# A change to a kernel

A Trainium2 kernel in raw Bass. Each change is traced through the code before it is run; then its result is given, and at the end why.

## The inputs

The reference program's inputs, by name, type and shape:

~~~text
x: float32 [128, 32, 512]
cond_128: float32 [128, 128]
fside_S_0: float32 [32]
L0_cond_weight: float32 [32, 8, 9]
L0_cond_c_weight: float32 [32, 128]
L0_ffn_base_W: float32 [512, 512]
L0_ffn_base_b: float32 [512]
L0_ffn_router_W: float32 [15, 512]
L0_ffn_router_b: float32 [15]
L0_ffn_A: float32 [8, 16, 512]
L0_ffn_B: float32 [8, 512, 16]
L0_ffn_expert_map: int32 [15]
~~~

## The kernel

This version passes the check below. Lines that stand in the diff are not repeated here, as marked.

~~~python
from contextlib import ExitStack
import concourse.bass as bass
from concourse import mybir
F32 = mybir.dt.float32
F32R = mybir.dt.float32r
I32 = mybir.dt.int32
ALU = mybir.AluOpType
ACT = mybir.ActivationFunctionType
AX_X = mybir.AxisListType.X
P = 128
N, C, L = 128, 32, 512
TAPS, GROUPS, PAD = 9, 4, 4
E, R = 8, 16
ROUTES = 2 * E - 1
TOP = E
LORA_SCALE = 32.0 / 16.0
# ... lines 17 to 26 stand in the diff
def build(nc, x_blocks, x_rows, conv_w, cond_t, cond_w, conv_b, base_w, base_b, down_w, router_b,
          up_w, expert_map, out):
    ctx = ExitStack()
    with ctx:
        def sb(name, shape, dt=F32):
            return ctx.enter_context(nc.sbuf_tensor(name, shape, dt))
        def pb(name, shape):
# ... lines 34 to 50 stand in the diff
        up_lo = sb("up_lo", [P, L], F32R)
        map_i = sb("map_i", [P, ROUTES], I32)
# ... lines 53 to 63 stand in the diff
        exps = [sb(f"exps{i}", [P, ROUTES]) for i in range(2)]
        total = [sb(f"total{i}", [P, 1]) for i in range(2)]
        inv = [sb(f"inv{i}", [P, 1]) for i in range(2)]
        rest = [sb(f"rest{i}", [P, ROUTES]) for i in range(2)]
        chosen = [sb(f"chosen{i}", [P, ROUTES]) for i in range(2)]
        weight = [sb(f"weight{i}", [P, ROUTES]) for i in range(2)]
        spread = [sb(f"spread{i}", [P, E, ROUTES]) for i in range(2)]
        expert_w = [sb(f"expert_w{i}", [P, E]) for i in range(2)]
# ... lines 72 to 82 stand in the diff
        down_in = sem("down_in")
# ... lines 84 to 93 stand in the diff
        up_lo_ready = sem("up_lo_ready")
# ... lines 95 to 105 stand in the diff
        logits_ready = sem("logits_ready")
        top_ready = sem("top_ready")
        shifted_ready = sem("shifted_ready")
        exps_ready = sem("exps_ready")
        inv_ready = sem("inv_ready")
        rest_ready = sem("rest_ready")
        chosen_ready = sem("chosen_ready")
        weight_ready = sem("weight_ready")
        spread_ready = sem("spread_ready")
        expert_w_ready = sem("expert_w_ready")
        hw_ready = sem("hw_ready")
        hwt_done = sem("hwt_done")
        hw_hi_ready = sem("hw_hi_ready")
        hw_lo_ready = sem("hw_lo_ready")
# ... lines 120 to 159 stand in the diff
                        .then_inc(stored[(k - 1) % XRING], 16)
                if up_to_tile(t, TILES - 3):
# ... lines 162 to 168 stand in the diff
                .then_inc(stored[(TILES - 1) % XRING], 16)
            for i in range(XRING):
# ... lines 171 to 212 stand in the diff
        def _(pool):
            nc.gpsimd.memset(ident[:, :], 0.0).then_inc(ident_zeroed, 1)
            pool.wait_ge(ident_zeroed, 1)
# ... lines 216 to 289 stand in the diff
                nc.tensor.matmul(out_ps[k % 2][:, :], hw_hi[k % 2][:, :], up_lo[:, :],
                                 start=False, stop=False)
                pe.wait_ge(hw_lo_ready, t + 1)
                nc.tensor.matmul(out_ps[k % 2][:, :], hw_lo[k % 2][:, :], up_hi[:, :],
                                 start=False, stop=True).then_inc(out_done, 1)
# ... lines 295 to 316 stand in the diff
                nc.vector.tensor_tensor(xr[k][:, :], out_ps[k % 2][:, :], xr[k][:, :], ALU.add)\
                    .then_inc(out_added, 1)
            def add_router_b(t, k):
# ... lines 320 to 325 stand in the diff
                dve.wait_ge(top_ready, t + 1)
                nc.vector.tensor_scalar(shifted[i][:, :], logits[i][:, :], top[i][:, 0:1], None,
                                        ALU.subtract).then_inc(shifted_ready, 1)
                nc.vector.match_replace(rest[i][:, :], top[i][:, :], logits[i][:, :], LOWEST)\
                    .then_inc(rest_ready, 1)
                dve.wait_ge(rest_ready, t + 1)
                nc.vector.tensor_tensor(chosen[i][:, :], rest[i][:, :], logits[i][:, :],
                                        ALU.not_equal).then_inc(chosen_ready, 1)
                dve.wait_ge(exps_ready, t + 1)
                nc.vector.reciprocal(inv[i][:, :], total[i][:, :]).then_inc(inv_ready, 1)
                dve.wait_ge(chosen_ready, t + 1)
                dve.wait_ge(inv_ready, t + 1)
                nc.vector.scalar_tensor_tensor(out=weight[i][:, :], in0=exps[i][:, :],
                                               scalar=inv[i][:, 0:1], in1=chosen[i][:, :],
                                               op0=ALU.mult, op1=ALU.mult).then_inc(weight_ready, 1)
                dve.wait_ge(weight_ready, t + 1)
                nc.vector.tensor_tensor(spread[i][:, :, :], is_expert[:, :, :],
                                        weight[i][:, :].unsqueeze(1).to_broadcast([P, E, ROUTES]),
                                        ALU.mult).then_inc(spread_ready, 1)
# ... lines 345 to 386 stand in the diff
           L0_ffn_router_W, L0_ffn_router_b, L0_ffn_A, L0_ffn_B, L0_ffn_expert_map):
# ... lines 388 to 418 stand in the diff
        "router_b": L0_ffn_router_b,
        "up_w": np.asarray(L0_ffn_B).transpose(0, 2, 1).reshape(E * R, L),
        "expert_map": L0_ffn_expert_map,
    }
    nc = bacc.Bacc("TRN2", target_bir_lowering=False, num_devices=1)
    arrays, args = {}, []
    for name, a in given.items():
        a = np.ascontiguousarray(a)
        arrays[name] = a
        args.append(nc.dram_tensor(name, a.shape, mybir.dt.from_np(a.dtype), kind="ExternalInput").ap())
    out = nc.dram_tensor("out", (TILES, P, L), F32, kind="ExternalOutput").ap()
    build(nc, *args, out)
    r = run_bass_kernel_spmd(nc, [arrays], core_ids=[0])
    return r.results[0]["out"].reshape(N, C, L)
~~~

## The check

Each version is built for the chip and then run in the instruction-level simulator with its race detector on. The run must end, and the outputs must be finite and agree with the reference within bounds. A version can fail by a data race, a semaphore race, a deadlock, NaN or inf, wrong values, a read of memory that it has not written, or a refusal by the build. The simulator fills memory that was never written with NaN and refuses most reads of bytes that still belong to an earlier tile. The race detector takes semaphore waits and drains, with what follows from them, as order. Queue order serves between TensorE's matmuls and transposes, except in the row-tile case below; on another engine it does not order a compute instruction's write after an earlier compute instruction's read, whatever the distance. It also counts as data races, when nothing orders them, two engines on one PSUM bank and 32-partition quadrant, reads included; two matmuls from different row tiles of one tiling mode into one bank and quadrant; and two Pool instructions in which different Q7 cores both read or both write the same 16 partitions, the cores being counted from each operand's start partition. A wait on an engine's compute instruction covers its earlier compute instructions. Most reads of SBUF or PSUM bytes last written under another tensor's name are refused, padding included.

## Change 1, to the kernel above

~~~diff
--- before.py
+++ after.py
@@ -17,10 +17,14 @@
 LOWEST = -3.0e38
 Q = P // C
 TILES = N // Q
-PH = P // C
-M = L // PH
-BLOCKS = 3
-MP = M + 2
+HALVES = 2
+CH = C // HALVES
+PAIR = 2 * Q
+BP = P // CH
+M = L // BP
+MI = M + 1
+BLOCKS = 2
+RUNS = BP // 2
 HL = E * R + ROUTES
 XRING = 4
 UNROLL = 4
@@ -34,17 +38,18 @@
             return ctx.enter_context(nc.psum_tensor(name, shape, F32))
         def sem(name):
             return ctx.enter_context(nc.semaphore(name))
-        conv_sb = sb("conv_sb", [P, BLOCKS, PH * C])
+        conv_sb = sb("conv_sb", [P, HALVES, BLOCKS, P])
+        conv_hi = sb("conv_hi", [P, HALVES, BLOCKS, P], F32R)
+        conv_lo = sb("conv_lo", [P, HALVES, BLOCKS, P], F32R)
         cond_t_sb = sb("cond_t_sb", [P, N])
-        cond_w_sb = sb("cond_w_sb", [P, C])
-        conv_b_sb = sb("conv_b_sb", [P, C])
-        ctx_nc = sb("ctx_nc", [P, C])
-        ctx_all = sb("ctx_all", [P, N * C])
-        base_sb = sb("base_sb", [P, PH, L])
-        base_hi = sb("base_hi", [P, PH, L], F32R)
-        base_lo = sb("base_lo", [P, PH, L], F32R)
+        cond_w_sb = sb("cond_w_sb", [P, HALVES, P])
+        conv_b_sb = sb("conv_b_sb", [P, HALVES])
+        cond_sb = sb("cond_sb", [P, HALVES, N])
+        base_sb = sb("base_sb", [P, RUNS, L])
+        base_hi = sb("base_hi", [P, RUNS, L], F32R)
+        base_lo = sb("base_lo", [P, RUNS, L], F32R)
         base_b_sb = sb("base_b_sb", [P, L])
-        down_sb = sb("down_sb", [P, PH, HL])
+        down_sb = sb("down_sb", [P, RUNS, HL])
         router_b_sb = sb("router_b_sb", [P, ROUTES])
         up_sb = sb("up_sb", [P, L])
         up_hi = sb("up_hi", [P, L], F32R)
@@ -53,11 +58,14 @@
         map_f = sb("map_f", [P, ROUTES])
         is_expert = sb("is_expert", [P, E, ROUTES])
         ident = sb("ident", [P, P])
-        xb = [sb(f"xb{i}", [P, Q, MP]) for i in range(XRING)]
+        x_in = [sb(f"x_in{i}", [P, HALVES, PAIR, MI]) for i in range(2)]
+        x_hi = [sb(f"x_hi{i}", [P, HALVES, PAIR, MI], F32R) for i in range(2)]
+        x_lo = [sb(f"x_lo{i}", [P, HALVES, PAIR, MI], F32R) for i in range(2)]
+        y_rows = [sb(f"y_rows{i}", [P, HALVES, PAIR, M]) for i in range(2)]
         xr = [sb(f"xr{i}", [P, L]) for i in range(XRING)]
-        y = [sb(f"y{i}", [P, PH, Q, C]) for i in range(2)]
-        y_hi = [sb(f"y_hi{i}", [P, PH, P], F32R) for i in range(2)]
-        y_lo = [sb(f"y_lo{i}", [P, PH, P], F32R) for i in range(2)]
+        y = [sb(f"y{i}", [P, RUNS, P]) for i in range(2)]
+        y_hi = [sb(f"y_hi{i}", [P, RUNS, P], F32R) for i in range(2)]
+        y_lo = [sb(f"y_lo{i}", [P, RUNS, P], F32R) for i in range(2)]
         logits = [sb(f"logits{i}", [P, ROUTES]) for i in range(2)]
         top = [sb(f"top{i}", [P, TOP]) for i in range(2)]
         shifted = [sb(f"shifted{i}", [P, ROUTES]) for i in range(2)]
@@ -72,11 +80,12 @@
         hw = [sb(f"hw{i}", [P, E * R]) for i in range(2)]
         hw_hi = [sb(f"hw_hi{i}", [P, P], F32R) for i in range(2)]
         hw_lo = [sb(f"hw_lo{i}", [P, P], F32R) for i in range(2)]
-        conv_ps = [pb(f"conv_ps{i}", [P, Q, PH, C]) for i in range(2)]
+        conv_ps = [pb(f"conv_ps{h}", [P, PAIR, M]) for h in range(HALVES)]
+        turn_ps = pb("turn_ps", [P, Q // 2, HALVES, BP, CH])
         down_ps = [pb(f"down_ps{i}", [P, 512]) for i in range(2)]
-        hwt_ps = [pb(f"hwt_ps{i}", [P, 512]) for i in range(2)]
+        hwt_ps = pb("hwt_ps", [P, 512])
         out_ps = [pb(f"out_ps{i}", [P, L]) for i in range(2)]
-        ctx_ps = hwt_ps[0][:, 0:C]
+        cond_ps = down_ps[1][:, 0:HALVES * N].rearrange("p (h n) -> p h n", h=HALVES)
         conv_w_in = sem("conv_w_in")
         cond_in = sem("cond_in")
         base_in = sem("base_in")
@@ -84,10 +93,11 @@
         up_in = sem("up_in")
         base_b_in = sem("base_b_in")
         router_in = sem("router_in")
-        ctx_summed = sem("ctx_summed")
-        ctx_biased = sem("ctx_biased")
-        ctx_stored = sem("ctx_stored")
-        ctx_in = sem("ctx_in")
+        conv_hi_ready = sem("conv_hi_ready")
+        conv_lo_ready = sem("conv_lo_ready")
+        x_lo_first = sem("x_lo_first")
+        cond_summed = sem("cond_summed")
+        cond_biased = sem("cond_biased")
         base_hi_ready = sem("base_hi_ready")
         base_lo_ready = sem("base_lo_ready")
         up_hi_ready = sem("up_hi_ready")
@@ -95,11 +105,16 @@
         map_ready = sem("map_ready")
         ident_zeroed = sem("ident_zeroed")
         ident_ready = sem("ident_ready")
-        xb_in = [sem(f"xb_in{i}") for i in range(XRING)]
-        xr_in = [sem(f"xr_in{i}") for i in range(XRING)]
+        x_loaded = [sem(f"x_loaded{i}") for i in range(2)]
+        xr_loaded = [sem(f"xr_loaded{i}") for i in range(XRING)]
         stored = [sem(f"stored{i}") for i in range(XRING)]
+        x_hi_ready = sem("x_hi_ready")
+        x_lo_ready = sem("x_lo_ready")
         conv_done = sem("conv_done")
-        y_ready = sem("y_ready")
+        y_rows_ready = sem("y_rows_ready")
+        turned = sem("turned")
+        y_even_ready = sem("y_even_ready")
+        y_odd_ready = sem("y_odd_ready")
         y_hi_ready = sem("y_hi_ready")
         y_lo_ready = sem("y_lo_ready")
         down_done = sem("down_done")
@@ -120,40 +135,44 @@
         out_done = sem("out_done")
         xr_biased = sem("xr_biased")
         out_added = sem("out_added")
-        ctx_dram = nc.dram_tensor("ctx_dram", (N, C), F32, kind="Internal").ap()
         def each_step(eng, step):
-            for t in range(-1, UNROLL):
-                step(t, t % UNROLL)
-            with eng.Fori(1, TILES // UNROLL - 1) as group:
+            for t in range(-2, UNROLL):
+                step(t, t % UNROLL, t // 2)
+            with eng.Fori(1, TILES // UNROLL - 2) as group:
                 for k in range(UNROLL):
-                    step(group * UNROLL + k, k)
-            for t in range(TILES - UNROLL, TILES):
-                step(t, t % UNROLL)
+                    step(group * UNROLL + k, k, group * (UNROLL // 2) + k // 2)
+            for t in range(TILES - 2 * UNROLL, TILES):
+                step(t, t % UNROLL, t // 2)
         def from_tile(t, least):
             return not isinstance(t, int) or t >= least
         def up_to_tile(t, most):
             return not isinstance(t, int) or t <= most
+        def copy_turned(copy, t, k, j, ready):
+            for low in range(2):
+                src = turn_ps[j * M:(j + 1) * M, :, :, low * RUNS:(low + 1) * RUNS, :]
+                dst = y[k % 2][low * M:(low + 1) * M, :, j * (P // 2):(j + 1) * (P // 2)]
+                copy(dst.rearrange("m r (a o) -> m a r o", o=CH),
+                     src.rearrange("m a h r o -> m (a h) r o")).then_inc(ready, 1)
         block = ctx.enter_context(nc.Block())
         @block.sync
         def _(sync):
-            sync.dma_start(conv_sb[:, :, :], conv_w).then_inc(conv_w_in, 16)
-            sync.dma_start(xb[0][:, :, :], x_blocks[0]).then_inc(xb_in[0], 16)
-            sync.dma_start(down_sb[:, :, :], down_w).then_inc(down_in, 16)
-            for h in range(2):
-                rows = slice(h * PH // 2, (h + 1) * PH // 2)
-                sync.dma_start(base_sb[:, rows, :], base_w[:, rows, :]).then_inc(base_in, 16)
-            sync.dma_start(xb[1][:, :, :], x_blocks[1]).then_inc(xb_in[1], 16)
+            for h in range(HALVES):
+                sync.dma_start(x_in[0][:, h, :, :], x_blocks[0, :, h, :, :]).then_inc(x_loaded[0], 16)
+            for r in range(RUNS):
+                sync.dma_start(base_sb[:, r, :], base_w[:, r, :]).then_inc(base_in, 16)
+            sync.dma_start(x_in[1][:, :, :, :], x_blocks[1]).then_inc(x_loaded[1], 16)
             sync.dma_start(up_sb[:, :], up_w).then_inc(up_in, 16)
-            sync.dma_start(xr[0][:, :], x_rows[0]).then_inc(xr_in[0], 16)
-            for t in range(2, XRING):
-                sync.dma_start(xb[t][:, :, :], x_blocks[t]).then_inc(xb_in[t], 16)
-            sync.dma_start(xr[1][:, :], x_rows[1]).then_inc(xr_in[1], 16)
-            def step(t, k):
+            sync.dma_start(xr[0][:, :], x_rows[0]).then_inc(xr_loaded[0], 16)
+            sync.dma_start(xr[1][:, :], x_rows[1]).then_inc(xr_loaded[1], 16)
+            sync.wait_ge(x_lo_first, HALVES)
+            sync.dma_start(x_in[0][:, :, :, :], x_blocks[2]).then_inc(x_loaded[0], 16)
+            def step(t, k, p):
+                if k % 2 == 0 and up_to_tile(t, TILES - 10):
+                    sync.wait_ge(x_lo_ready, p + 2)
+                    sync.dma_start(x_in[k // 2][:, :, :, :], x_blocks[p + 4])\
+                        .then_inc(x_loaded[k // 2], 16)
                 if not from_tile(t, 0):
                     return
-                if up_to_tile(t, TILES - 1 - XRING):
-                    sync.wait_ge(conv_done, t + 1)
-                    sync.dma_start(xb[k][:, :, :], x_blocks[t + XRING]).then_inc(xb_in[k], 16)
                 if from_tile(t, 1):
                     sync.wait_ge(out_added, t)
                     sync.dma_start(out[t - 1], xr[(k - 1) % XRING][:, :])\
@@ -162,7 +181,7 @@
                     if from_tile(t, 2):
                         sync.wait_ge(stored[(k - 2) % XRING], (t - 2 - (k - 2) % XRING) * 4 + 16)
                     sync.dma_start(xr[(k + 2) % XRING][:, :], x_rows[t + 2])\
-                        .then_inc(xr_in[(k + 2) % XRING], 16)
+                        .then_inc(xr_loaded[(k + 2) % XRING], 16)
             each_step(sync, step)
             sync.wait_ge(out_added, TILES)
             sync.dma_start(out[TILES - 1], xr[(TILES - 1) % XRING][:, :])\
@@ -171,42 +190,57 @@
                 sync.wait_ge(stored[i], 16 * (TILES // XRING))
         @block.scalar
         def _(act):
+            act.dma_start(conv_sb[:, :, :, :], conv_w).then_inc(conv_w_in, 16)
             act.dma_start(cond_t_sb[:, :], cond_t).then_inc(cond_in, 16)
-            act.dma_start(cond_w_sb[:, :], cond_w).then_inc(cond_in, 16)
-            act.dma_start(conv_b_sb[:, :], conv_b.partition_broadcast(P)).then_inc(cond_in, 16)
+            act.dma_start(cond_w_sb[:, :, :], cond_w).then_inc(cond_in, 16)
+            act.dma_start(conv_b_sb[:, :], conv_b).then_inc(cond_in, 16)
+            act.dma_start(down_sb[:, :, :], down_w).then_inc(down_in, 16)
             act.dma_start(router_b_sb[:, :], router_b.partition_broadcast(P)).then_inc(router_in, 16)
             act.dma_start(map_i[:, :], expert_map.partition_broadcast(P)).then_inc(router_in, 16)
             act.dma_start(base_b_sb[:, :], base_b.partition_broadcast(P)).then_inc(base_b_in, 16)
-            act.wait_ge(ctx_biased, 1)
-            act.dma_start(ctx_dram, ctx_nc[:, :]).then_inc(ctx_stored, 16)
-            act.wait_ge(ctx_stored, 16)
-            act.dma_start(ctx_all[:, :], ctx_dram.rearrange("n c -> (n c)").partition_broadcast(P))\
-                .then_inc(ctx_in, 16)
-            act.wait_ge(base_in, 32)
-            for r in range(PH):
+            act.wait_ge(conv_w_in, 16)
+            nc.scalar.activation(conv_hi[:, :, :, :], conv_sb[:, :, :, :], ACT.Copy)\
+                .then_inc(conv_hi_ready, 1)
+            act.wait_ge(x_loaded[0], 16 * HALVES)
+            for h in range(HALVES):
+                nc.scalar.activation(x_hi[0][:, h, :, :], x_in[0][:, h, :, :], ACT.Copy)\
+                    .then_inc(x_hi_ready, 1)
+            act.wait_ge(base_in, 16 * RUNS)
+            for r in range(RUNS):
                 nc.scalar.activation(base_hi[:, r, :], base_sb[:, r, :], ACT.Copy)\
                     .then_inc(base_hi_ready, 1)
             act.wait_ge(up_in, 16)
             nc.scalar.activation(up_hi[:, :], up_sb[:, :], ACT.Copy, scale=LORA_SCALE)\
                 .then_inc(up_hi_ready, 1)
-            def step(t, k):
+            def step(t, k, p):
+                if k % 2 == 0 and up_to_tile(t, TILES - 6):
+                    i = k // 2
+                    act.wait_ge(x_loaded[i], (p + 2 - i) * 8 + 16 + (16 if i == 0 else 0))
+                    if from_tile(t, 0):
+                        act.wait_ge(conv_done, t + 2)
+                    nc.scalar.activation(x_hi[i][:, :, :, :], x_in[i][:, :, :, :], ACT.Copy)\
+                        .then_inc(x_hi_ready, 1)
                 if from_tile(t, 0):
                     act.wait_ge(shifted_ready, t + 1)
                     nc.scalar.activation(exps[k % 2][:, :], shifted[k % 2][:, :], ACT.Exp,
                                          accum_out=total[k % 2][:, :]).then_inc(exps_ready, 1)
-                if up_to_tile(t, TILES - 2):
-                    act.wait_ge(y_ready, t + 2)
+                if from_tile(t, -1) and up_to_tile(t, TILES - 2):
+                    if from_tile(t, 1):
+                        act.wait_ge(down_done, t)
+                        act.wait_ge(y_lo_ready, t)
+                    act.wait_ge(turned, t + 2)
+                    copy_turned(nc.scalar.copy, t + 1, k + 1, 1, y_odd_ready)
+                    act.wait_ge(y_even_ready, 2 * t + 4)
+                    act.wait_ge(y_odd_ready, 2 * t + 4)
                     if from_tile(t, 1):
                         act.wait_ge(out_done, t)
-                        act.wait_ge(y_lo_ready, t)
-                    nc.scalar.activation(y_hi[(k + 1) % 2][:, :, :],
-                                         y[(k + 1) % 2][:, :, :, :].rearrange("p r q c -> p r (q c)"),
+                    nc.scalar.activation(y_hi[(k + 1) % 2][:, :, :], y[(k + 1) % 2][:, :, :],
                                          ACT.Copy).then_inc(y_hi_ready, 1)
                 if from_tile(t, 0):
-                    act.wait_ge(hwt_done, t + 1)
                     if from_tile(t, 2):
                         act.wait_ge(out_done, t - 1)
-                    nc.scalar.activation(hw_hi[k % 2][:, :], hwt_ps[k % 2][:, 0:P], ACT.Copy)\
+                    act.wait_ge(hwt_done, t + 1)
+                    nc.scalar.activation(hw_hi[k % 2][:, :], hwt_ps[:, 0:P], ACT.Copy)\
                         .then_inc(hw_hi_ready, 1)
             each_step(act, step)
         @block.gpsimd
@@ -216,74 +250,105 @@
             nc.gpsimd.affine_select(out=ident[:, :], in_=ident[:, :], compare_op=ALU.not_equal,
                                     fill=1.0, base=0, pattern=[[-1, P]], channel_multiplier=1)\
                 .then_inc(ident_ready, 1)
-            for r in range(PH):
-                pool.wait_ge(base_hi_ready, r + 1)
-                nc.gpsimd.tensor_tensor(base_lo[:, r, :], base_sb[:, r, :],
-                                        base_hi[:, r, :].bitcast(F32), ALU.subtract)\
-                    .then_inc(base_lo_ready, 1)
             pool.wait_ge(base_b_in, 16)
-            def step(t, k):
-                if up_to_tile(t, TILES - 2):
+            def step(t, k, p):
+                if k % 2 == 0 and up_to_tile(t, TILES - 6):
+                    i = k // 2
+                    pool.wait_ge(x_hi_ready, p + 3 + 1)
+                    nc.gpsimd.tensor_tensor(x_lo[i][:, :, :, :], x_in[i][:, :, :, :],
+                                            x_hi[i][:, :, :, :].bitcast(F32), ALU.subtract)\
+                        .then_inc(x_lo_ready, 1)
+                if from_tile(t, -1) and up_to_tile(t, TILES - 2):
                     pool.wait_ge(y_hi_ready, t + 2)
-                    nc.gpsimd.tensor_tensor(y_lo[(k + 1) % 2][:, :, :],
-                                            y[(k + 1) % 2][:, :, :, :].rearrange("p r q c -> p r (q c)"),
+                    nc.gpsimd.tensor_tensor(y_lo[(k + 1) % 2][:, :, :], y[(k + 1) % 2][:, :, :],
                                             y_hi[(k + 1) % 2][:, :, :].bitcast(F32), ALU.subtract)\
                         .then_inc(y_lo_ready, 1)
                 if from_tile(t, 0):
-                    pool.wait_ge(xr_in[k], (t - k) * 4 + 16)
+                    pool.wait_ge(xr_loaded[k], (t - k) * 4 + 16)
                     nc.gpsimd.tensor_tensor(xr[k][:, :], xr[k][:, :], base_b_sb[:, :], ALU.add)\
                         .then_inc(xr_biased, 1)
             each_step(pool, step)
         @block.tensor
         def _(pe):
             pe.wait_ge(cond_in, 48)
-            nc.tensor.matmul(ctx_ps, cond_t_sb[:, :], cond_w_sb[:, :], start=True, stop=True)\
-                .then_inc(ctx_summed, 1)
-            pe.wait_ge(conv_w_in, 16)
-            def conv(t, k):
-                pe.wait_ge(xb_in[k], (t - k) * 4 + 16)
-                if from_tile(t, 2):
-                    pe.wait_ge(y_ready, t - 1)
-                for q in range(Q):
-                    for b in range(BLOCKS):
-                        mm = nc.tensor.matmul(conv_ps[k % 2][:, q, :, :], xb[k][:, q, b:b + M],
-                                              conv_sb[:, b, :], start=b == 0, stop=b == BLOCKS - 1)
+            for h in range(HALVES):
+                mm = nc.tensor.matmul(cond_ps[:, h, :], cond_w_sb[:, h, :], cond_t_sb[:, :],
+                                      start=True, stop=True)
+            mm.then_inc(cond_summed, 1)
+            pe.wait_ge(conv_lo_ready, 1)
+            def conv(t, k, p):
+                i, h = (k // 2 + 1) % 2, k % 2
+                if from_tile(t, 0):
+                    pe.wait_ge(y_rows_ready, t + 1)
+                if from_tile(t, 0):
+                    pe.wait_ge(x_lo_ready, p + 1)
+                else:
+                    pe.wait_ge(x_lo_first, k % 2 + 1)
+                n = 0
+                for b in range(BLOCKS):
+                    for w, a in ((conv_hi, x_hi), (conv_lo, x_hi), (conv_hi, x_lo)):
+                        mm = nc.tensor.matmul(conv_ps[h][:, :, :], w[:, h, b, :],
+                                              a[i][:, h, :, b:b + M], start=n == 0,
+                                              stop=n == 3 * BLOCKS - 1)
+                        n += 1
                 mm.then_inc(conv_done, 1)
+            def turn(t, k, p):
+                i = (k // 2) % 2
+                pe.wait_ge(y_rows_ready, t + 2 - k % 2)
+                if from_tile(t, 1):
+                    pe.wait_ge(y_even_ready, 2 * t)
+                    pe.wait_ge(y_odd_ready, 2 * t)
+                for a in range(Q // 2):
+                    for h in range(HALVES):
+                        first = Q * (k % 2) + 2 * a
+                        mm = nc.tensor.transpose(
+                            turn_ps[:, a, h, :, :].rearrange("p r o -> p (r o)"),
+                            y_rows[i][:, h, first:first + 2, :].rearrange("p n m -> p (n m)"),
+                            ident[:, :])
+                mm.then_inc(turned, 1)
             def down(t, k):
-                pe.wait_ge(y_ready, t + 1)
+                pe.wait_ge(y_even_ready, 2 * t + 2)
+                pe.wait_ge(y_odd_ready, 2 * t + 2)
                 if from_tile(t, 2):
                     pe.wait_ge(hw_ready, t - 1)
-                for r in range(PH):
-                    mm = nc.tensor.matmul(down_ps[k % 2][:, 0:HL],
-                                          y[k % 2][:, r, :, :].rearrange("p q c -> p (q c)"),
-                                          down_sb[:, r, :], start=r == 0, stop=r == PH - 1)
+                for r in range(RUNS):
+                    mm = nc.tensor.matmul(down_ps[k % 2][:, 0:HL], y[k % 2][:, r, :],
+                                          down_sb[:, r, :], start=r == 0, stop=r == RUNS - 1)
                 mm.then_inc(down_done, 1)
-            def step(t, k):
-                if up_to_tile(t, TILES - 2):
-                    conv(t + 1, (k + 1) % UNROLL)
+            def linear(t, k, runs):
+                for r in runs:
+                    for n, (a, w) in enumerate(((y_hi, base_hi), (y_hi, base_lo), (y_lo, base_hi))):
+                        nc.tensor.matmul(out_ps[k % 2][:, :], a[k % 2][:, r, :], w[:, r, :],
+                                         start=r == 0 and n == 0, stop=False)
+            def step(t, k, p):
+                if up_to_tile(t, TILES - 3):
+                    conv(t, k, p)
+                if not from_tile(t, -1):
+                    return
                 if not from_tile(t, 0):
+                    pe.wait_ge(ident_ready, 1)
+                    turn(t + 1, k + 1, p + 1)
                     pe.wait_ge(down_in, 16)
-                    down(t + 1, (k + 1) % UNROLL)
-                    pe.wait_ge(base_lo_ready, PH)
+                    down(t + 1, k + 1)
+                    pe.wait_ge(base_lo_ready, RUNS)
                     return
-                pe.wait_ge(y_lo_ready, t + 1)
                 if from_tile(t, 2):
                     pe.wait_ge(out_added, t - 1)
-                for r in range(PH):
-                    for a, w in ((y_hi, base_hi), (y_hi, base_lo), (y_lo, base_hi)):
-                        nc.tensor.matmul(out_ps[k % 2][:, :], a[k % 2][:, r, :], w[:, r, :],
-                                         start=r == 0 and w is base_hi and a is y_hi, stop=False)
+                pe.wait_ge(y_lo_ready, t + 1)
+                linear(t, k, range(RUNS // 2))
+                if up_to_tile(t, TILES - 2):
+                    turn(t + 1, k + 1, p)
+                linear(t, k, range(RUNS // 2, RUNS))
+                if from_tile(t, 1):
+                    pe.wait_ge(hw_lo_ready, t)
                 pe.wait_ge(hw_ready, t + 1)
-                if not from_tile(t, 1):
-                    pe.wait_ge(ident_ready, 1)
-                    pe.wait_ge(ctx_biased, 1)
-                    pe.wait_ge(up_lo_ready, 1)
-                if from_tile(t, 2):
-                    pe.wait_ge(hw_lo_ready, t - 1)
-                nc.tensor.transpose(hwt_ps[k % 2][:, 0:P], hw[k % 2][:, :], ident[:, :])\
+                nc.tensor.transpose(hwt_ps[:, 0:P], hw[k % 2][:, :], ident[:, :])\
                     .then_inc(hwt_done, 1)
                 if up_to_tile(t, TILES - 2):
-                    down(t + 1, (k + 1) % UNROLL)
+                    if not from_tile(t, 1):
+                        pe.wait_ge(cond_biased, HALVES)
+                        pe.wait_ge(up_lo_ready, 1)
+                    down(t + 1, k + 1)
                 pe.wait_ge(hw_hi_ready, t + 1)
                 nc.tensor.matmul(out_ps[k % 2][:, :], hw_hi[k % 2][:, :], up_hi[:, :],
                                  start=False, stop=False)
@@ -295,22 +360,37 @@
             each_step(pe, step)
         @block.vector
         def _(dve):
-            dve.wait_ge(cond_in, 48)
-            dve.wait_ge(ctx_summed, 1)
-            nc.vector.tensor_tensor(ctx_nc[:, :], ctx_ps, conv_b_sb[:, :], ALU.add)\
-                .then_inc(ctx_biased, 1)
+            dve.wait_ge(conv_hi_ready, 1)
+            nc.vector.tensor_tensor(conv_lo[:, :, :, :], conv_sb[:, :, :, :],
+                                    conv_hi[:, :, :, :].bitcast(F32), ALU.subtract)\
+                .then_inc(conv_lo_ready, 1)
+            for h in range(HALVES):
+                dve.wait_ge(x_hi_ready, h + 1)
+                nc.vector.tensor_tensor(x_lo[0][:, h, :, :], x_in[0][:, h, :, :],
+                                        x_hi[0][:, h, :, :].bitcast(F32), ALU.subtract)\
+                    .then_inc(x_lo_first, 1)
+            dve.wait_ge(cond_summed, 1)
+            for h in range(HALVES):
+                nc.vector.tensor_scalar(cond_sb[:, h, :], cond_ps[:, h, :], conv_b_sb[:, h:h + 1],
+                                        None, ALU.add).then_inc(cond_biased, 1)
             dve.wait_ge(router_in, 32)
             nc.vector.tensor_copy(map_f[:, :], map_i[:, :]).then_inc(map_ready, 1)
             dve.wait_ge(map_ready, 1)
             for e in range(E):
                 nc.vector.tensor_scalar(is_expert[:, e, :], map_f[:, :], float(e), None,
                                         ALU.is_equal).then_inc(map_ready, 1)
-            dve.wait_ge(up_hi_ready, 1)
-            nc.vector.scalar_tensor_tensor(out=up_lo[:, :], in0=up_sb[:, :], scalar=LORA_SCALE,
-                                           in1=up_hi[:, :].bitcast(F32), op0=ALU.mult,
-                                           op1=ALU.subtract).then_inc(up_lo_ready, 1)
+            dve.wait_ge(cond_biased, HALVES)
             dve.wait_ge(map_ready, 1 + E)
-            dve.wait_ge(ctx_in, 16)
+            def rest_of_weights():
+                for r in range(RUNS):
+                    dve.wait_ge(base_hi_ready, r + 1)
+                    nc.vector.tensor_tensor(base_lo[:, r, :], base_sb[:, r, :],
+                                            base_hi[:, r, :].bitcast(F32), ALU.subtract)\
+                        .then_inc(base_lo_ready, 1)
+                dve.wait_ge(up_hi_ready, 1)
+                nc.vector.scalar_tensor_tensor(out=up_lo[:, :], in0=up_sb[:, :], scalar=LORA_SCALE,
+                                               in1=up_hi[:, :].bitcast(F32), op0=ALU.mult,
+                                               op1=ALU.subtract).then_inc(up_lo_ready, 1)
             def add_out(t, k):
                 dve.wait_ge(xr_biased, t + 1)
                 dve.wait_ge(out_done, t + 1)
@@ -320,6 +400,15 @@
                 dve.wait_ge(down_done, t + 1)
                 nc.vector.tensor_tensor(logits[k % 2][:, :], down_ps[k % 2][:, E * R:HL],
                                         router_b_sb[:, :], ALU.add).then_inc(logits_ready, 1)
+            def condition(t, k, p):
+                i, h = (k // 2 + 1) % 2, k % 2
+                if from_tile(t, 2):
+                    dve.wait_ge(turned, t - k % 2)
+                dve.wait_ge(conv_done, t + 3)
+                c = cond_sb[:, h, bass.ds((p + 1) * PAIR, PAIR)]
+                nc.vector.tensor_tensor(y_rows[i][:, h, :, :], conv_ps[h][:, :, :],
+                                        c.unsqueeze(2).to_broadcast([P, PAIR, M]), ALU.add)\
+                    .then_inc(y_rows_ready, 1)
             def route(t, k):
                 i = k % 2
                 nc.vector.max(top[i][:, :], logits[i][:, :]).then_inc(top_ready, 1)
@@ -345,42 +434,39 @@
                 dve.wait_ge(spread_ready, t + 1)
                 nc.vector.tensor_reduce(expert_w[i][:, :], spread[i][:, :, :], AX_X, ALU.add)\
                     .then_inc(expert_w_ready, 1)
-                dve.wait_ge(expert_w_ready, t + 1)
                 if from_tile(t, 2):
                     dve.wait_ge(hwt_done, t - 1)
+                dve.wait_ge(expert_w_ready, t + 1)
                 nc.vector.tensor_tensor(
                     hw[i][:, :].rearrange("p (e r) -> p e r", e=E),
                     down_ps[i][:, 0:E * R].rearrange("p (e r) -> p e r", e=E),
                     expert_w[i][:, :].unsqueeze(2).to_broadcast([P, E, R]),
                     ALU.mult).then_inc(hw_ready, 1)
-            def condition(t, k):
-                i = k % 2
-                dve.wait_ge(conv_done, t + 1)
-                if from_tile(t, 2):
-                    dve.wait_ge(down_done, t - 1)
-                    dve.wait_ge(y_lo_ready, t - 1)
-                c = ctx_all[:, bass.ds(t * (Q * C), Q * C)].rearrange("p (q c) -> p q c", q=Q)
-                nc.vector.tensor_tensor(y[i][:, :, :, :].rearrange("p r q c -> p q r c"),
-                                        conv_ps[i][:, :, :, :],
-                                        c.unsqueeze(2).to_broadcast([P, Q, PH, C]),
-                                        ALU.add).then_inc(y_ready, 1)
-            def step(t, k):
+            def step(t, k, p):
                 if from_tile(t, 0):
                     add_router_b(t, k)
                     dve.wait_ge(logits_ready, t + 1)
                 if from_tile(t, 1):
                     add_out(t - 1, (k - 1) % UNROLL)
+                if up_to_tile(t, TILES - 3):
+                    condition(t, k, p)
                 if from_tile(t, 0):
                     route(t, k)
-                if up_to_tile(t, TILES - 2):
-                    condition(t + 1, (k + 1) % UNROLL)
+                if from_tile(t, -1) and up_to_tile(t, TILES - 2):
+                    if from_tile(t, 1):
+                        dve.wait_ge(down_done, t)
+                        dve.wait_ge(y_lo_ready, t)
+                    dve.wait_ge(turned, t + 2)
+                    copy_turned(nc.vector.tensor_copy, t + 1, k + 1, 0, y_even_ready)
                 if from_tile(t, 0):
                     dve.wait_ge(hw_hi_ready, t + 1)
                     if from_tile(t, 2):
                         dve.wait_ge(out_done, t - 1)
-                    nc.vector.tensor_tensor(hw_lo[k % 2][:, :], hwt_ps[k % 2][:, 0:P],
+                    nc.vector.tensor_tensor(hw_lo[k % 2][:, :], hwt_ps[:, 0:P],
                                             hw_hi[k % 2][:, :].bitcast(F32), ALU.subtract)\
                         .then_inc(hw_lo_ready, 1)
+                elif from_tile(t, -1):
+                    rest_of_weights()
             each_step(dve, step)
             add_out(TILES - 1, (TILES - 1) % UNROLL)
 def kernel(x, cond_128, fside_S_0, L0_cond_weight, L0_cond_c_weight, L0_ffn_base_W, L0_ffn_base_b,
@@ -388,31 +474,36 @@
     import numpy as np
     from concourse import bacc
     from concourse.bass_utils import run_bass_kernel_spmd
+    def in_turn_order(a):
+        return np.asarray(a).reshape(TILES, 2, Q // 2, -1).transpose(0, 2, 1, 3).reshape(a.shape)
     x = np.asarray(x)
-    blocks = x.reshape(N, C, M, PH).transpose(3, 1, 0, 2)
-    blocks = np.pad(blocks, ((0, 0), (0, 0), (0, 0), (1, 1))).reshape(P, TILES, Q, MP)
+    per = C // GROUPS
+    blocks = np.pad(in_turn_order(x), ((0, 0), (0, 0), (PAD, BP - PAD)))
+    blocks = blocks.reshape(N // PAIR, PAIR, HALVES, CH, MI, BP).transpose(0, 5, 3, 2, 1, 4)
     w = np.asarray(L0_cond_weight)
-    per = C // GROUPS
-    conv = np.zeros((PH, C, BLOCKS, PH, C), w.dtype)
+    conv = np.zeros((BP, CH, HALVES, BLOCKS, BP, CH), w.dtype)
     for b in range(BLOCKS):
-        for s in range(PH):
-            for r in range(PH):
-                tap = PH * b + s - r
+        for s in range(BP):
+            for r in range(BP):
+                tap = BP * b + s - r
                 if 0 <= tap < TAPS:
                     for g in range(GROUPS):
-                        own = slice(g * per, (g + 1) * per)
-                        conv[s, own, b, r, own] = w[own, :, tap].T
+                        h, own = g * per // CH, slice(g * per % CH, g * per % CH + per)
+                        conv[s, own, h, b, r, own] = w[g * per:(g + 1) * per, :, tap].T
+    def by_output_row(a):
+        a = np.asarray(a).reshape(HALVES, CH, -1)
+        return np.stack([a] * BP).transpose(0, 2, 1, 3).reshape(P, HALVES, -1)
     def by_position(a):
-        a = np.asarray(a).reshape(-1, M, PH)
-        return a.transpose(1, 2, 0)
+        a = np.asarray(a).reshape(-1, M, 2, RUNS)
+        return a.transpose(2, 1, 3, 0).reshape(P, RUNS, -1)
     down = np.concatenate([by_position(L0_ffn_A), by_position(L0_ffn_router_W)], axis=2)
     given = {
-        "x_blocks": blocks.transpose(1, 0, 2, 3),
+        "x_blocks": blocks.reshape(N // PAIR, P, HALVES, PAIR, MI),
         "x_rows": x.reshape(TILES, P, L),
-        "conv_w": conv.reshape(P, BLOCKS, PH * C),
-        "cond_t": np.asarray(cond_128).T,
-        "cond_w": np.asarray(L0_cond_c_weight).T,
-        "conv_b": fside_S_0,
+        "conv_w": conv.reshape(P, HALVES, BLOCKS, P),
+        "cond_t": in_turn_order(cond_128).T,
+        "cond_w": by_output_row(L0_cond_c_weight).transpose(2, 1, 0),
+        "conv_b": by_output_row(fside_S_0).reshape(P, HALVES),
         "base_w": by_position(L0_ffn_base_W),
         "base_b": L0_ffn_base_b,
         "down_w": down,
~~~

### Trace

1. Hunks in order.
- Constants: Q=4, TILES=32, HALVES=2, CH=16, PAIR=8, BP=8, M=64, MI=65, BLOCKS=2, RUNS=4, HL=143.
- Buffers: `conv_hi/lo`, `cond_sb`, `x_in/x_hi/x_lo`, `y_rows` are new, and `y` is reshaped. PSUM gets `conv_ps` by half and `turn_ps`, with a single `hwt_ps` and `cond_ps` inside `down_ps[1]`.
- Semaphores: `x_loaded`, `x_hi_ready`, `x_lo_ready`, `x_lo_first`, `y_rows_ready`, `turned`, `y_even_ready`, `y_odd_ready` and the `cond_*` ones; `ctx_*` goes.
- `each_step` starts at -2 and passes p; `copy_turned` is new.
- Sync, ACT, Pool, PE and DVE bodies move to pair-wise conv with transposes; `base_lo` moves to DVE.
- Host layouts: `in_turn_order`, `by_output_row`, `by_position`.

2. Space. Each conv bank is 8·64=512 fp32 and `turn_ps` is 2·2·8·16=512. Banks: 2 conv + 1 turn + 2 down + 1 hwt + 2 out = 8, exactly the eight that the Trainium skill's PSUM page gives. In SBUF the three x families take 6·4160 B, and `ctx_all` (16 KiB) leaves. No pressure there.

3. Loop cover. Steps -2..3, then `Fori(1, 6)`. The old form had `Fori(1, 7)` followed by 28..31, so the end is exclusive: groups 1..5 give t=4..23, and the tail is 24..31. Every tile is visited once. p=t//2; for t=-2, k=2 and p=-1.

4. Is the x ring counted rightly? Pair 0 arrives in two DMAs, so `x_loaded[0]`=32; pair 1 gives `x_loaded[1]`=16; pair 2 brings slot 0 to 48. ACT at t=-2: i=1, wait (−1+2−1)·8+16=16. At t=0: i=0, (2)·8+16+16=48. Pair 14 (t=24, p=12): 14·8+32=144, which is 32+7·16. Each reload follows `x_lo_ready` p+2, Pool's read of the same slot, and Pool itself waited for ACT through `x_hi_ready`. Pair 2's load waits `x_lo_first` 2, which follows both ACT halves. Last load: t=22, p+4=15. Pool's `x_hi_ready` p+4 is 3 at t=-2: two initial plus one. The counts agree.

5. `x_hi[i]` reuse. At t=0 ACT overwrites pair 0 after `conv_done` 2, which is conv steps -2 and -1. At t=26 it waits 28, conv steps through 25, pair 13's second half. `x_lo` reuse follows transitively through `x_hi_ready`. PE waits `x_lo_ready` p+1: at t=0 it is 1 (pair 1), at t=29 it is 15, and Pool makes 15 (t=-2..26 by two).

6. conv banks. PE writes `conv_ps[h]` after `y_rows_ready` t+1; DVE's count after step t-2 is t+1. DVE waits `conv_done` t+3, PE's count after step t. The group starts at n=0 and ends at n=5, alone in its bank.

7. `y_rows` and turning. Slot i at t=2 is pair 2 over pair 0; the wait `turned` t−k%2=2 means tiles 0 and 1 are done. At t=3 it is again 2. Turn of tile 0 waits `y_rows_ready` 2, tile 1 waits 2, tile 2 waits 4, tile 31 waits 32; DVE makes 32 in steps -2..29. With k+1=4 the slot is (4//2)%2=0, right for tile 4. `turn_ps` is rewritten for tile t after `y_even_ready` and `y_odd_ready` reach 2t, two increments per earlier tile.

8. Do DVE and ACT collide in `turn_ps`? DVE takes `turn_ps[0:64]` (j=0), ACT `turn_ps[64:128]` (j=1). The Trainium skill's PSUM page keeps conflicts to one bank and one 32-partition quadrant, and these are quadrants 0–1 against 2–3. Destinations are disjoint columns of `y`, 0:64 and 64:128. Each operand is partition plus three dims (4,4,16), and (a h) merges since the strides are 256 and 128. Legal for both engines.

9. `y` reuse. Tile t+1 overwrites tile t-1 after `down_done` t and `y_lo_ready` t on both writers. Pool's `y_lo` followed ACT's read of `y`, so that read is covered too. `y_hi` waits `out_done` t as well. `down` for tile t waits 2t+2 on both copy semaphores; ACT waits 2t+4 for tile t+1. These agree.

10. Single `hwt_ps`. PE waits `hw_lo_ready` t before tile t. DVE's `hw_lo` waits `hw_hi_ready` t+1, so ACT's and DVE's reads never overlap and both precede the next transpose. `hw_hi` and `hw_lo` wait `out_done` t-1. `hw` waits `hwt_done` t-1.

11. `cond_ps` shares bank `down_ps[1]`. The first other write there is `down(1)`, at step 0, behind `pe.wait_ge(cond_biased, HALVES)`. `down(0)` uses `down_ps[0]`. It is a view of the same tensor, so the name matches. DVE waits for its own `cond_biased` before reading `cond_sb`.

12. Deadlock? At step t (odd, the tight case), PE runs conv(t), linear's first half, then turn(t+1), which needs DVE's condition(t). That comes after `add_out(t-1)`, which needs only `out_done` t from PE's previous step, and needs `conv_done` t+3, already issued. DVE then routes; ACT's exp stands ahead of its odd copy, so `exps_ready` arrives. DVE sets `hw_ready` and copies after `turned` t+2, which PE set before its wait on `hw_ready`. PE transposes, ACT finishes `y_hi` then `hw_hi`, and PE's `down(t+1)` has both copies. Pool's `y_lo` for PE step t comes from Pool step t-1. At t=-1 DVE copies before `rest_of_weights`, while PE waits for `base_lo_ready` last; ACT's `base_hi` predates its steps. Sync step t needs Pool's step-t `x_lo`, then `out_added` t from DVE step t; loads run two tiles or pairs ahead. No cycle.

13. Same-engine hazards. DVE's routing buffers keep their order through its waits, with `down_done` t+1 following PE's wait `hw_ready` t-1. ACT's rewrite of `exps` follows `shifted_ready`, covering DVE's earlier reads. Pool operands all begin at partition 0.

14. Values. Padded position 8m+r+tap = 8(m+b)+s gives tap=8b+s−r, as built. Column order j·64+a·32+h·16+o means token 2j+a; `y_rows` holds 2a+j, and `in_turn_order` swaps exactly those for x and cond. Partition low·64+m, run r is position 8m+4·low+r, as `by_position` has it. Bias and cond weights are repeated per output row (r, o). The conv now uses three split products, hi·hi, lo·hi and hi·lo; the dropped lo·lo is tiny, though a near tie in the top eight could flip.

15. Weighing. No line yields a failure. The riskiest new access is the pair of copies out of `turn_ps`, closed by the quadrant split and by the waits of `turn` on 2t. What remains doubtful is expression arithmetic such as `2 * t` in the builder and split precision before the routing. The forecast is a pass.

Verdict before the run: it passes the check (chance of passing: 84 in 100).

### Result

The version passed the check.

## Why change 1 passed

A near version failed with a semaphore race:

~~~text
SemaphoreRace: Pool (I-523) increments semaphore 129:x_lo_ready from 1 to 2 and is not ordered after PE (I-634)'s wait for it >= 1, which can be met by DVE (I-1383) (incremented it to 1) and also by this update: on hardware the wait may pass after either.
~~~

From that version to this one:

~~~diff
--- before.py
+++ after.py
@@ -96,4 +96,5 @@
         conv_hi_ready = sem("conv_hi_ready")
         conv_lo_ready = sem("conv_lo_ready")
+        x_lo_first = sem("x_lo_first")
         cond_summed = sem("cond_summed")
         cond_biased = sem("cond_biased")
@@ -164,7 +165,9 @@
             sync.dma_start(xr[0][:, :], x_rows[0]).then_inc(xr_loaded[0], 16)
             sync.dma_start(xr[1][:, :], x_rows[1]).then_inc(xr_loaded[1], 16)
+            sync.wait_ge(x_lo_first, HALVES)
+            sync.dma_start(x_in[0][:, :, :, :], x_blocks[2]).then_inc(x_loaded[0], 16)
             def step(t, k, p):
                 if k % 2 == 0 and up_to_tile(t, TILES - 10):
-                    sync.wait_ge(x_lo_ready, p + 3)
+                    sync.wait_ge(x_lo_ready, p + 2)
                     sync.dma_start(x_in[k // 2][:, :, :, :], x_blocks[p + 4])\
                         .then_inc(x_loaded[k // 2], 16)
@@ -278,5 +281,8 @@
                 if from_tile(t, 0):
                     pe.wait_ge(y_rows_ready, t + 1)
-                pe.wait_ge(x_lo_ready, p + 2)
+                if from_tile(t, 0):
+                    pe.wait_ge(x_lo_ready, p + 1)
+                else:
+                    pe.wait_ge(x_lo_first, k % 2 + 1)
                 n = 0
                 for b in range(BLOCKS):
@@ -361,7 +367,7 @@
             for h in range(HALVES):
                 dve.wait_ge(x_hi_ready, h + 1)
-                lo = nc.vector.tensor_tensor(x_lo[0][:, h, :, :], x_in[0][:, h, :, :],
-                                             x_hi[0][:, h, :, :].bitcast(F32), ALU.subtract)
-            lo.then_inc(x_lo_ready, 1)
+                nc.vector.tensor_tensor(x_lo[0][:, h, :, :], x_in[0][:, h, :, :],
+                                        x_hi[0][:, h, :, :].bitcast(F32), ALU.subtract)\
+                    .then_inc(x_lo_first, 1)
             dve.wait_ge(cond_summed, 1)
             for h in range(HALVES):
~~~

The easiest place to break was the readiness count of `x_lo`, since two engines write those tiles: DVE makes pair 0, and Pool makes every later pair.

In the near version both incremented `x_lo_ready`. DVE's `lo.then_inc(x_lo_ready, 1)` was meant as count 1 and Pool's first as count 2. PE's first conv, at t=-2 with p=-1, waited `p + 2` = 1. Pool's first subtract waits, past Pool's own setup and `base_b_in`, only for ACT's third `x_hi_ready`, and nothing puts it after DVE's pair-0 subtracts or after PE's wait. Pool could therefore supply the 1 while `x_lo[0]` was unwritten. The message says this: Pool raises `x_lo_ready` from 1 to 2, unordered after PE's wait for `>= 1`, which either engine can meet.

Here DVE signals `.then_inc(x_lo_first, 1)` per half, and PE at t=-2 and -1 waits `pe.wait_ge(x_lo_first, k % 2 + 1)`, that is 1 and 2. `x_lo_ready` is left to Pool alone, so the thresholds drop by one: PE's `p + 1` is 1 at t=0, and sync's `p + 2` is 1 at t=-2. Sync loads pair 2 over pair 0 after `sync.wait_ge(x_lo_first, HALVES)`.

The deciding rule, that a wait must not be meetable by different unordered increments, comes from the message; the check only names a semaphore race as a failure.

On a chip. No chip run of this version is shown, and a pass in the simulator leaves that open.

The trace in hindsight. Steps 4 and 5 decide it in part. They recount both semaphores correctly: `x_lo_first` 2 before pair 2's load, and `x_lo_ready` 15 at t=29 from Pool's fifteen increments. They never ask whether two engines could meet one wait, so the real risk is closed by the counts, not named; step 15 puts the riskiest access at `turn_ps`.

Step 12 is false in one place: `add_out(t-1)` "needs only `out_done` t". It also waits for `xr_biased` t, from Pool's step t-1; that adds no cycle.

The result settles the doubts of steps 14 and 15 for this run: `2 * t` builds, and the split products stay within the bounds. No step rested on left-out lines.

To carry over. When a ring's first fill is done by one engine and its later fills by another, check that no wait on a shared semaphore can be met by the later engine's increment before the first engine's; if one can, order the later increment after the wait or after the first engine's increments, or count each producer on its own semaphore and recompute every threshold.
